# Synchronisation of the prologue's PSUM evacuation between the Scalar and Vector engines in a fused GAT + GIN residual-layernorm kernel

A Trainium2 kernel in raw Bass, reviewed for correctness before it was run.

## The reference

~~~python
import numpy as np
import jax
import jax.numpy as jnp
def _softmax(x, axis=-1):
    return jax.nn.softmax(x, axis=axis)
def _gelu(x):
    return jax.nn.gelu(x, approximate=True)
def _silu(x):
    return jax.nn.silu(x)
def _sigmoid(x):
    return jax.nn.sigmoid(x)
def _layernorm(x, axis=-1, eps=1e-05):
    m = jnp.mean(x, axis=axis, keepdims=True)
    v = jnp.var(x, axis=axis, keepdims=True)
    return (x - m) / jnp.sqrt(v + eps)
def _scatter_add(tgt, idx, src, axis=0):
    return tgt.at[idx].add(src)
def _segment_sum(src, seg, n):
    return jax.ops.segment_sum(src, seg, n)
kernel_name = 'mk_adj_resnorm_d2_adj_r2_29b0ca'
def setup_inputs(seed: int=0):
    np.random.seed(seed)
    _w = jnp.asarray
    def _rec_inputs():
        import jax
        import jax.numpy as jnp
        _gk = jax.random.key(seed)
        x = -0.000929 + 1 * jax.random.normal(jax.random.fold_in(_gk, 1), (4096, 128), jnp.float32)
        _a = jax.random.bernoulli(jax.random.fold_in(_gk, 2), 0.000488281, (4096, 4096))
        _a = jnp.logical_or(_a, jnp.swapaxes(_a, -1, -2))
        _a = jnp.logical_or(_a, jnp.eye(4096, dtype=bool))
        _af = _a.astype(jnp.float32)
        adj = _af
        return (x, adj)
    x, adj = _rec_inputs()
    def _L0_gnn_setup():
        import jax, jax.numpy as jnp
        import numpy as np
        N = 2048
        IN_F = 128
        OUT_F = 128
        H = 4
        FH = OUT_F // H
        ALPHA = 0.2
        DENSITY = 0.01
        key = jax.random.key(seed)
        k1, k2, k3, k4 = jax.random.split(key, 4)
        h = jax.random.normal(k1, (N, IN_F), dtype=jnp.float32)
        adj = (jax.random.uniform(k2, (N, N)) < DENSITY).astype(jnp.float32)
        adj = adj.at[jnp.arange(N), jnp.arange(N)].set(1.0)
        W = jax.random.normal(k3, (IN_F, H * FH), dtype=jnp.float32) / np.sqrt(IN_F)
        a = jax.random.normal(k4, (H, 2 * FH), dtype=jnp.float32) * 0.1
        return {'h': h, 'adj': adj, 'W': W, 'a': a}
    _L0_gnn_all = _L0_gnn_setup()
    _L0_gnn_in = {k: v for k, v in _L0_gnn_all.items() if k in ('W', 'a')}
    del _L0_gnn_all
    def _L1_gnn_setup():
        import jax, jax.numpy as jnp
        import numpy as np
        N = 4096
        D = 128
        L = 3
        def _cxin_conv(x, a, eps, W, b):
            ax = a @ x
            h = ax + (1.0 + eps[0]) * ax
            for i in range(L):
                h = jax.nn.relu(h @ W[i].T + b[i])
            return h
        key = jax.random.key(seed)
        ks = jax.random.split(key, 8)
        s = 1.0 / np.sqrt(D)
        return {'x1': jax.random.normal(ks[0], (N, D), jnp.float32), 'x2': jax.random.normal(ks[1], (N, D), jnp.float32), 'G1': jax.random.uniform(ks[2], (N, N), jnp.float32), 'G2': jax.random.uniform(ks[3], (N, N), jnp.float32), 'eps1': jnp.zeros((1,), jnp.float32), 'eps2': jnp.zeros((1,), jnp.float32), 'W1': jax.random.normal(ks[4], (L, D, D), jnp.float32) * s, 'b1': jnp.zeros((L, D), jnp.float32), 'W2': jax.random.normal(ks[5], (L, D, D), jnp.float32) * s, 'b2': jnp.zeros((L, D), jnp.float32), 'Wm': jax.random.normal(ks[6], (D, 2 * D), jnp.float32) * (1.0 / np.sqrt(2 * D)), 'bm': jnp.zeros((D,), jnp.float32)}
    _L1_gnn_all = _L1_gnn_setup()
    _L1_gnn_in = {k: v for k, v in _L1_gnn_all.items() if k in ('x2', 'eps1', 'eps2', 'W1', 'b1', 'W2', 'b2', 'Wm', 'bm')}
    del _L1_gnn_all
    return {'x': x, 'adj': adj, 'L0_gnn_W': _L0_gnn_in['W'], 'L0_gnn_a': _L0_gnn_in['a'], 'L1_gnn_x2': _L1_gnn_in['x2'], 'L1_gnn_eps1': _L1_gnn_in['eps1'], 'L1_gnn_eps2': _L1_gnn_in['eps2'], 'L1_gnn_W1': _L1_gnn_in['W1'], 'L1_gnn_b1': _L1_gnn_in['b1'], 'L1_gnn_W2': _L1_gnn_in['W2'], 'L1_gnn_b2': _L1_gnn_in['b2'], 'L1_gnn_Wm': _L1_gnn_in['Wm'], 'L1_gnn_bm': _L1_gnn_in['bm']}
def reference(x, adj, L0_gnn_W, L0_gnn_a, L1_gnn_x2, L1_gnn_eps1, L1_gnn_eps2, L1_gnn_W1, L1_gnn_b1, L1_gnn_W2, L1_gnn_b2, L1_gnn_Wm, L1_gnn_bm):
    import jax
    import jax.numpy as jnp
    def _L0_gnn_ref(h, adj, W, a):
        import jax, jax.numpy as jnp
        import numpy as np
        N = 2048
        IN_F = 128
        OUT_F = 128
        H = 4
        FH = OUT_F // H
        ALPHA = 0.2
        DENSITY = 0.01
        n = h.shape[0]
        hp = (h @ W).reshape(n, H, FH)
        a_src, a_dst = (a[:, :FH], a[:, FH:])
        s = jnp.einsum('nhf,hf->hn', hp, a_src)
        d = jnp.einsum('nhf,hf->hn', hp, a_dst)
        e = jax.nn.leaky_relu(s[:, :, None] + d[:, None, :], ALPHA)
        e = jnp.where(adj[None, :, :] > 0, e, -jnp.inf)
        attn = jax.nn.softmax(e, axis=2)
        out = jnp.einsum('hij,jhf->ihf', attn, hp).reshape(n, H * FH)
        return jax.nn.elu(out)
    def _L1_gnn_ref(x1, x2, G1, G2, eps1, eps2, W1, b1, W2, b2, Wm, bm):
        import jax, jax.numpy as jnp
        import numpy as np
        N = 4096
        D = 128
        L = 3
        def _cxin_conv(x, a, eps, W, b):
            ax = a @ x
            h = ax + (1.0 + eps[0]) * ax
            for i in range(L):
                h = jax.nn.relu(h @ W[i].T + b[i])
            return h
        out1 = _cxin_conv(x1, G1, eps1, W1, b1)
        out2 = _cxin_conv(x2, G2, eps2, W2, b2)
        merged = jnp.concatenate((out1, out2), axis=1)
        return merged @ Wm.T + bm
    x = _layernorm(x + _L0_gnn_ref(x, adj, L0_gnn_W, L0_gnn_a), axis=-1)
    x = _layernorm(x + _L1_gnn_ref(x, L1_gnn_x2, adj, adj, L1_gnn_eps1, L1_gnn_eps2, L1_gnn_W1, L1_gnn_b1, L1_gnn_W2, L1_gnn_b2, L1_gnn_Wm, L1_gnn_bm), axis=-1)
    return x
_drawn_inputs = setup_inputs
def setup_inputs(seed=0):
    import zlib
    import numpy as np
    out = dict(_drawn_inputs(seed))
    spreads = {'L1_gnn_b1': (0.0, 0.1), 'L1_gnn_b2': (0.0, 0.1), 'L1_gnn_bm': (0.0, 0.1)}
    factors = {}
    for name, (base, spread) in spreads.items():
        noise = np.random.default_rng([zlib.crc32(name.encode()), seed]).standard_normal(out[name].shape)
        drawn = base * np.exp(spread * noise) if base else spread * noise
        out[name] = jnp.asarray(drawn.astype(out[name].dtype))
    for name, factor in factors.items():
        out[name] = (out[name] * factor).astype(out[name].dtype)
    return out
~~~

## The kernel before

This version failed with a data race:

~~~text
PsumBankConflict: PSUM bank conflict (core 0): Activation READ(ps) and the earlier DVE READ(ps) both use PSUM bank 0, partitions 0-31, and nothing orders them: the earlier instruction is DVE instruction #5 and engine Activation is only synchronized with DVE instructions through #4. Two engines may not access one 2048-byte PSUM bank within the same 32-partition quadrant at the same time, reads included and whether or not their bytes overlap (here partitions 0-127 on DVE and 0-127 on Activation): the bank is one single-ported RAM per partition and the hardware does not arbitrate. On trn2 the NEFF runs to completion and NRT reports TRAINIUM_NC_ERROR_TYPE_PSUM_COLLISION (NRT_EXEC_COMPLETED_WITH_ERR, code 1004), a colliding read can return corrupted data and a colliding Activation or DVE write is mostly dropped; measured for every pairing of a PE write, an Activation read or write and a DVE read or write in one block, clean across quadrants and across banks. Order the two with a semaphore wait, or put them on different banks. (neuron-cc's scheduler fences such pairs, in a pass concourse does not run; Tile serializes the accesses to each PSUM bank.)
Prior Instruction I-4725 : DVE TensorCopy wait:S[pe_pro]>=9 out=[dt.float32@ds_set:[[256, 128], [1, 16]]] in=[dt.float32@ps_set+128:[[4096, 128], [256, 2], [1, 8]]] 
[cut]
~~~

~~~python
from contextlib import ExitStack
import concourse.bass as bass
from concourse import mybir
F32 = mybir.dt.float32
F16 = mybir.dt.float16
F8 = mybir.dt.float8e4
U8 = mybir.dt.uint8
I32 = mybir.dt.int32
ALU = mybir.AluOpType
ACT = mybir.ActivationFunctionType
X = mybir.AxisListType.X
RMAX = bass.bass_isa.ReduceOp.max
P = 128
Q = 32
NB = P // Q
K = 4
FP8_ONE = 56.0
STEP_GAIN = 2.0 ** 60
SPLIT = 2.0 ** 11
HP_TOP = 2.0 ** 13
Y_GAIN = 2.0 ** 10
RING = 4
ACT_STEPS = 10
SLOPE = 0.2
LN_EPS = 1e-5
def gat_gin_resnorm_kernel(nc, x, adj, w, a, x2, eps1, eps2, w1, b1, w2, b2, wm, bm, out):
    N, F = x.shape
    H, FH = a.shape[0], a.shape[1] // 2
    NT = N // P
    NC = NT // K
    CH = K * P
    JB = N // NB
    G = FH + 1
    HB = 4 * G
    ACC = H * HB + H * 2 * G
    BANK0 = 3 * HB
    L = w1.shape[0]
    with ExitStack() as ctx:
        def sb(name, shape, dt):
            return ctx.enter_context(nc.sbuf_tensor(name, shape, dt))
        def sem(name):
            return ctx.enter_context(nc.semaphore(name))
        s_dram = nc.dram_tensor("s_rows", [H, N], F32).ap()
        xs = sb("xs", [P, NT, F], F32)
        gat = sb("gat", [P, NT, F], F32)
        hv = sb("hv", [P, NT, H, HB], F16)
        rows = sb("rows", [P, 2, NB, JB], F32)
        mask = sb("mask", [P, 2, NB * JB], U8)
        maskT = sb("maskT", [P, 2, NC, CH], I32)
        ring = sb("ring", [P, RING, H, CH], I32)
        s_all = sb("s_all", [P, 2, H, CH], F32)
        sums = sb("sums", [P, K, ACC], F32)
        ident = sb("ident", [P, P], F32)
        wext = sb("wext", [P, F + 2 * H], F32)
        ds = sb("ds", [P, NT, 2 * H], F32)
        dneg = sb("dneg", [P, NT, H], F32)
        dbig = sb("dbig", [P, NT, H], F32)
        uw = sb("uw", [P, 2, NT, H], F32)
        top = sb("top", [P, H + 1], F32)
        topall = sb("topall", [P, H + 1], F32)
        hscale = sb("hscale", [P, 1], F32)
        rden = sb("rden", [P, K, H], F32)
        x2top = sb("x2top", [P, 4], F32)
        wt = sb("wt", [P, 2 * L + 2, P], F32)
        bias = sb("bias", [P, 2 * L], F32)
        bm_all = sb("bm_all", [P, F], F32)
        gain = sb("gain", [P, 2], F32)
        eps_all = sb("eps_all", [P, 2], F32)
        mean = sb("mean", [P, NT], F32)
        var = sb("var", [P, NT], F32)
        std = sb("std", [P, NT], F32)
        rstd = sb("rstd", [P, NT], F32)
        ps = ctx.enter_context(nc.psum_tensor("ps", [P, 8, 512], F32))
        flat_ring = ring[:].rearrange("p r h i -> p (r h i)").bitcast(F32)
        xT = flat_ring[:, 0:N]
        wraw = flat_ring[:, N:N + (2 * L + 2) * P].rearrange("p (l n) -> p l n", n=P)
        t_a = flat_ring[:, 0:NT * F].rearrange("p (t f) -> p t f", f=F)
        t_b = flat_ring[:, NT * F:2 * NT * F].rearrange("p (t f) -> p t f", f=F)
        s_rows = s_all[:].rearrange("p r h i -> p (r h i)")[0:H, :]
        flat_sums = sums[:].rearrange("p t n -> p (t n)")
        part = flat_sums[:, 0:2 * NT * G].rearrange("p (r t g) -> p r t g", r=2, g=G)
        a_all = flat_sums[:, 2 * NT * G:2 * NT * G + H * 2 * FH].rearrange("p (h f) -> p h f", h=H)
        vz = flat_sums[:, ACC * K - 2 * NT * H:ACC * K].rearrange("p (q t h) -> p q t h", q=2, h=H)
        yx = hv[:].rearrange("p t h n -> p (t h n)")[:, 0:4 * NT * F].rearrange(
            "p (q t f) -> p q t f", q=4, f=F)
        hid = s_all[:].rearrange("p r h i -> p (r h) i")
        res = flat_sums[:, 0:3 * K * F].rearrange("p (r k f) -> p r k f", r=3, f=F)
        ring8 = ring[:].rearrange("p r h i -> p (r h i)").bitcast(U8).rearrange(
            "p (r h i k) -> p r h i k", r=RING, h=H, k=K)
        ringf8 = ring[:].rearrange("p r h i -> p (r h i)").bitcast(F8).rearrange(
            "p (r h i k) -> p r h i k", r=RING, h=H, k=K)
        maskTf8 = maskT[:].rearrange("p r c i -> p (r c i)").bitcast(F8).rearrange(
            "p (r c i k) -> p r c i k", r=2, c=NC, k=K)
        x_v = x.rearrange("(b c w k) f -> b w c (k f)", b=NB, c=NC, w=Q)
        x2_v = x2.rearrange("(b c w k) f -> b w c (k f)", b=NB, c=NC, w=Q)
        out_v = out.rearrange("(b c w k) f -> c b w (k f)", b=NB, c=NC, w=Q)
        adj_v = adj.rearrange("(B c w k) (b j) -> c k b w B j", B=NB, c=NC, w=Q, b=NB)
        s_v = s_dram.rearrange("h (c i) -> c h i", i=CH)
        x_landed = sem("x_landed")
        w_landed = sem("w_landed")
        gin_w_landed = sem("gin_w_landed")
        x2_landed = sem("x2_landed")
        adj_landed = [sem(f"adj_landed{r}") for r in range(2)]
        s_stored = sem("s_stored")
        s_landed = [sem(f"s_landed{r}") for r in range(2)]
        out_stored = sem("out_stored")
        ident_zero = sem("ident_zero")
        ident_ready = sem("ident_ready")
        topall_ready = sem("topall_ready")
        wext_ready = sem("wext_ready")
        pe_pro = sem("pe_pro")
        act_pro = sem("act_pro")
        dve_pro = sem("dve_pro")
        chain = sem("chain")
        vz_ready = sem("vz_ready")
        uw_ready = sem("uw_ready")
        exp_ready = sem("exp_ready")
        part_ready = sem("part_ready")
        first_ready = sem("first_ready")
        rest_ready = sem("rest_ready")
        second_ready = sem("second_ready")
        masked = sem("masked")
        turned = sem("turned")
        act_steps = sem("act_steps")
        dve_steps = sem("dve_steps")
        b_ready = sem("b_ready")
        b_used = sem("b_used")
        acc_done = sem("acc_done")
        act_evac = sem("act_evac")
        dve_evac = sem("dve_evac")
        g_chain = sem("g_chain")
        den_ready = sem("den_ready")
        rden_ready = sem("rden_ready")
        combined = sem("combined")
        neg_ready = sem("neg_ready")
        elu_exp = sem("elu_exp")
        cent_ready = sem("cent_ready")
        sq_ready = sem("sq_ready")
        var_ready = sem("var_ready")
        std_ready = sem("std_ready")
        y_ready = sem("y_ready")
        y_first = sem("y_first")
        y_second = sem("y_second")
        x2_top = sem("x2_top")
        x2_topall = sem("x2_topall")
        x2_scale = sem("x2_scale")
        x2_first = sem("x2_first")
        x2_second = sem("x2_second")
        gin_done = sem("gin_done")
        hid_ready = sem("hid_ready")
        mlp_done = sem("mlp_done")
        merged = sem("merged")
        sum_ready = sem("sum_ready")
        o_sq = sem("o_sq")
        o_var = sem("o_var")
        o_std = sem("o_std")
        o_ready = sem("o_ready")
        passed = sem("passed")
        def wait(eng, s, value):
            if not isinstance(value, int) or value > 0:
                eng.wait_ge(s, value)
        def wait_apart(eng, counts):
            for q, v in counts:
                wait(eng, q, v)
            eng.sem_inc(passed, 1)
        def attention_chunks(eng, chunk):
            chunk(0, 0)
            with eng.Fori(0, (NC - 2) // 2) as i:
                chunk(i * 2 + 1, 1)
                chunk(i * 2 + 2, 0)
            chunk(NC - 1, 1)
        steps = [(k, h) for k in range(K) for h in range(H)]
        act_share, dve_share = steps[:ACT_STEPS], steps[ACT_STEPS:]
        block = ctx.enter_context(nc.Block())
        @block.sync
        def _(sp):
            sp.dma_start(wext[:, 0:F], w).then_inc(w_landed, 16)
            sp.dma_start(a_all, a.partition_broadcast(P)).then_inc(w_landed, 16)
            for b in range(NB):
                sp.dma_start(xs[b * Q:(b + 1) * Q, :, :].rearrange("p (c k) f -> p c (k f)", k=K),
                             x_v[b]).then_inc(x_landed, 16)
            def load_chunk(n, c):
                for t in range(K):
                    wait(sp, masked, n * K + t - 1)
                    for b in range(NB):
                        sp.dma_start(rows[b * Q:(b + 1) * Q, t % 2, :, :],
                                     adj_v[c, t, b]).then_inc(adj_landed[t % 2], 16)
            for l in range(L):
                sp.dma_start(wraw[:, l, :], w1[l]).then_inc(gin_w_landed, 16)
                sp.dma_start(wraw[:, L + l, :], w2[l]).then_inc(gin_w_landed, 16)
            sp.dma_start(wraw[:, 2 * L:2 * L + 2, :],
                         wm.rearrange("o (q i) -> o q i", q=2)).then_inc(gin_w_landed, 16)
            with nc.allow_non_contiguous_dma("a bias per partition"):
                sp.dma_start(bias[:, 0:L], b1.rearrange("l f -> f l")).then_inc(gin_w_landed, 16)
                sp.dma_start(bias[:, L:2 * L], b2.rearrange("l f -> f l")).then_inc(gin_w_landed, 16)
            sp.dma_start(bm_all[:], bm.partition_broadcast(P)).then_inc(gin_w_landed, 16)
            sp.dma_start(eps_all[:, 0:1], eps1.partition_broadcast(P)).then_inc(gin_w_landed, 16)
            sp.dma_start(eps_all[:, 1:2], eps2.partition_broadcast(P)).then_inc(gin_w_landed, 16)
            load_chunk(0, 0)
            with sp.Fori(1, NC) as n:
                load_chunk(n, n)
            with sp.Fori(0, NC) as n:
                load_chunk(n + NC, n)
        @block.gpsimd
        def _(pool):
            pool.memset(ident[:], 0.0).then_inc(ident_zero, 1)
            pool.wait_ge(ident_zero, 1)
            pool.affine_select(out=ident[:], in_=ident[:], compare_op=ALU.not_equal, fill=1.0, base=0,
                               pattern=[[-1, P]], channel_multiplier=1).then_inc(ident_ready, 1)
            pool.wait_ge(dve_pro, NC + NC)
            pool.dma_start(s_dram, s_rows).then_inc(s_stored, 16)
            pool.wait_ge(dve_pro, NC + NC + 1)
            pool.partition_all_reduce(topall[:], top[:], P, RMAX).then_inc(topall_ready, 1)
            pool.wait_ge(s_stored, 16)
            for n in range(2):
                pool.dma_start(s_all[:, n, :, :], s_v[n].partition_broadcast(P)).then_inc(s_landed[n], 16)
            def load_s(n, par):
                pool.wait_ge(act_steps, (n - 1) * NC)
                pool.wait_ge(dve_steps, (n - 1) * NC)
                pool.dma_start(s_all[:, par, :, :],
                               s_v[n].partition_broadcast(P)).then_inc(s_landed[par], 16)
            def combine(n, last=False):
                o = sums[:].rearrange("p t n -> p t n")
                full = o[:, :, 0:H * HB].rearrange("p t (h q g) -> p t h q g", h=H, q=4)
                az = o[:, :, H * HB:ACC].rearrange("p t (h q g) -> p t h q g", h=H, q=2)
                base = n * 4
                pool.wait_ge(act_evac, n * K + K)
                pool.wait_ge(dve_evac, n * K + K)
                for t in range(K):
                    last = pool.tensor_tensor(full[:, t, :, 2:4, :], az[:, t, :, :, :],
                                              full[:, t, :, 2:4, :], ALU.subtract)
                last.then_inc(g_chain, 1)
                wait_apart(pool, [(g_chain, base + 1)])
                for t in range(K):
                    last = pool.tensor_scalar(full[:, t, :, 1:4:2, :], full[:, t, :, 1:4:2, :],
                                              1.0 / SPLIT, None, ALU.mult)
                last.then_inc(g_chain, 1)
                pool.wait_ge(g_chain, base + 2)
                for t in range(K):
                    last = pool.tensor_tensor(full[:, t, :, 0:4:2, :], full[:, t, :, 0:4:2, :],
                                              full[:, t, :, 1:4:2, :], ALU.add)
                last.then_inc(g_chain, 1)
                pool.wait_ge(g_chain, base + 3)
                for q in range(2):
                    last = pool.tensor_tensor(
                        full[:, :, :, 2 * q, :], full[:, :, :, 2 * q, :],
                        uw[:, q, bass.ds(n * K, K), :].unsqueeze(3).to_broadcast([P, K, H, G]), ALU.mult)
                last.then_inc(g_chain, 1)
                pool.wait_ge(g_chain, base + 4)
                pool.tensor_tensor(full[:, :, :, 0, :], full[:, :, :, 0, :], full[:, :, :, 2, :],
                                   ALU.add).then_inc(den_ready, 1)
                pool.wait_ge(den_ready, n + 1)
                pool.wait_ge(rden_ready, n + 1)
                pool.tensor_tensor(
                    gat[:, bass.ds(n * K, K), :].rearrange("p t (h g) -> p t h g", h=H),
                    full[:, :, :, 0, 0:FH],
                    rden[:].unsqueeze(3).to_broadcast([P, K, H, FH]), ALU.mult).then_inc(combined, 1)
            pool.wait_ge(uw_ready, 2)
            with pool.Fori(0, (NC - 2) // 2) as i:
                combine(i * 2)
                load_s(i * 2 + 2, 0)
                combine(i * 2 + 1)
                load_s(i * 2 + 3, 1)
            combine(NC - 2)
            combine(NC - 1)
            pool.wait_ge(b_used, NC * NC)
            for b in range(NB):
                pool.dma_start(t_b[b * Q:(b + 1) * Q, :, :].rearrange("p (c k) f -> p c (k f)", k=K),
                               x2_v[b]).then_inc(x2_landed, 16)
            pool.wait_ge(x2_top, 1)
            pool.partition_all_reduce(x2top[:, 1:2], x2top[:, 0:1], P, RMAX).then_inc(x2_topall, 1)
            with pool.Fori(0, NC) as n:
                pool.wait_ge(o_ready, n + 1)
                for b in range(NB):
                    pool.dma_start(out_v[n, b],
                                   res[b * Q:(b + 1) * Q, 2, :, :].rearrange("p k f -> p (k f)")
                                   ).then_inc(out_stored, 16)
                pool.wait_ge(out_stored, (n + 1) * 16 * NB)
        @block.tensor
        def _(pe):
            pe.wait_ge(ident_ready, 1)
            pe.wait_ge(x_landed, 16 * NB)
            for g in range(NC):
                for k in range(K):
                    last = pe.transpose(ps[:, g, k * P:(k + 1) * P], xs[:, g * K + k, :], ident[:])
                last.then_inc(pe_pro, 1)
            pe.wait_ge(wext_ready, 1)
            for g in range(NC):
                pe.wait_ge(act_pro, g + 1)
                if g >= 4:
                    pe.wait_ge(act_pro, NC + g - 4 + 1)
                    pe.wait_ge(dve_pro, g - 4 + 1)
                if g == 0:
                    pe.wait_ge(act_pro, NC)
                for half in range(2):
                    bank = 2 * (g % 4) + half
                    for k in range(2):
                        t = g * K + 2 * half + k
                        last = pe.matmul(ps[:, bank, k * 256:k * 256 + F + 2 * H], xT[:, t * P:(t + 1) * P],
                                         wext[:], start=(k == 0), stop=(k == 1), skip_group_check=True)
                last.then_inc(pe_pro, 1)
            pe.wait_ge(act_pro, 2 * NC)
            pe.wait_ge(dve_pro, NC)
            for g in range(NC):
                pe.matmul(ps[0:H, g, :], wext[:, F + H:F + 2 * H], xT[:, g * CH:(g + 1) * CH],
                          start=True, stop=True).then_inc(pe_pro, 1)
            pe.wait_ge(gin_w_landed, 16 * (2 * L + 6))
            pe.wait_ge(dve_pro, 2 * NC)
            for j in range(2 * L + 2):
                last = pe.transpose(ps[:, j // 4, (j % 4) * P:(j % 4 + 1) * P], wraw[:, j, :], ident[:])
            last.then_inc(pe_pro, 1)
            pe.wait_ge(second_ready, 2 * H)
            pe.wait_ge(act_pro, 2 * NC + 1)
            def attend(n, par):
                for c in range(NC):
                    m = n * NC + c
                    wait_apart(pe, [(b_ready, m + 1)])
                    for t in range(K):
                        if c == 0:
                            wait_apart(pe, [(act_evac, n * K + (t + 1 - K)),
                                            (dve_evac, n * K + (t + 1 - K))])
                        for k in range(K):
                            cols = slice(t * P, (t + 1) * P)
                            for h in range(H):
                                bank, at = (2 * t, h * HB) if h < 3 else (2 * t + 1, 0)
                                mm = pe.matmul(ps[:, bank, at:at + HB], ringf8[:, c % RING, h, cols, k],
                                               hv[:, c * K + k, h, :],
                                               start=(c == 0 and k == 0 and h in (0, 3)),
                                               stop=(c == NC - 1 and k == K - 1), skip_group_check=True)
                            if t == K - 1 and k == K - 1:
                                mm.then_inc(b_used, 1)
                            mm = pe.matmul(ps[:, 2 * t + 1, HB:HB + H * 2 * G], maskTf8[:, par, c, cols, k],
                                           hv[:, c * K + k, :, 2 * G:4 * G],
                                           start=False, stop=(c == NC - 1 and k == K - 1),
                                           skip_group_check=True)
                        if c == NC - 1:
                            mm.then_inc(acc_done, 1)
            attention_chunks(pe, attend)
            def layers(n):
                def layer(l):
                    for q in range(2):
                        pe.wait_ge(hid_ready, n * (2 * L + 2) + 2 * l + q + 1)
                        pe.matmul(ps[:, 4 + q, :], wt[:, q * L + l, :], hid[:, 2 * q + l % 2, :],
                                  start=True, stop=True).then_inc(mlp_done, 1)
                def merge():
                    pe.wait_ge(hid_ready, n * (2 * L + 2) + 2 * L + 2)
                    wait(pe, sum_ready, n)
                    for k in range(K):
                        for q in range(2):
                            mm = pe.matmul(ps[:, 6, k * F:(k + 1) * F],
                                           hid[:, 2 * q + L % 2, k * P:(k + 1) * P], wt[:, 2 * L + q, :],
                                           start=(k == 0 and q == 0), stop=(q == 1), skip_group_check=True)
                    mm.then_inc(merged, 1)
                return [lambda l=l: layer(l) for l in range(L)] + [merge]
            def gather(n, par, before):
                work = layers(before) if before is not None else []
                wait_apart(pe, [(turned, n * K + (NC * K + K))])
                for c in range(NC):
                    if c == 0:
                        wait_apart(pe, [(hid_ready, n * (2 * L + 2) + (2 - 2 * (2 * L + 2)))])
                    for k in range(K):
                        for q in range(4):
                            mm = pe.matmul(ps[:, 2 * par + q // 2, :], yx[:, q, c * K + k, :],
                                           maskTf8[:, par, c, :, k],
                                           start=(c == 0 and k == 0 and q % 2 == 0),
                                           stop=(c == NC - 1 and k == K - 1 and q % 2 == 1))
                    if c == NC - 1:
                        mm.then_inc(gin_done, 1)
                    if work and c % 2 == 1:
                        work.pop(0)()
            pe.wait_ge(y_second, 1)
            pe.wait_ge(x2_second, 1)
            pe.wait_ge(act_evac, NC * K)
            pe.wait_ge(dve_evac, NC * K)
            gather(0, 0, None)
            gather(1, 1, 0)
            with pe.Fori(0, (NC - 2) // 2) as i:
                gather(i * 2 + 2, 0, i * 2 + 1)
                gather(i * 2 + 3, 1, i * 2 + 2)
            for step in layers(NC - 1):
                step()
        @block.scalar
        def _(act):
            for g in range(NC):
                act.wait_ge(pe_pro, g + 1)
                act.activation(xT[:, g * CH:(g + 1) * CH], ps[:, g, :], ACT.Copy).then_inc(act_pro, 1)
            for g in range(NC):
                act.wait_ge(pe_pro, NC + g + 1)
                for half in range(2):
                    t = g * K + 2 * half
                    last = act.activation(
                        gat[:, t:t + 2, :],
                        ps[:, 2 * (g % 4) + half, :].rearrange("p (k n) -> p k n", k=2)[:, :, 0:F], ACT.Copy)
                last.then_inc(act_pro, 1)
            act.wait_ge(exp_ready, 1)
            act.activation(vz[:, 0], ds[:, :, 0:H], ACT.Exp).then_inc(vz_ready, 1)
            act.activation(vz[:, 1], ds[:, :, 0:H], ACT.Exp, scale=SLOPE).then_inc(vz_ready, 1)
            act.wait_ge(exp_ready, 3)
            act.activation(uw[:, 0], uw[:, 0], ACT.Exp).then_inc(uw_ready, 1)
            act.activation(uw[:, 1], uw[:, 1], ACT.Exp, scale=-1.0).then_inc(uw_ready, 1)
            for j in range(2 * H):
                h, q = j // 2, j % 2
                act.wait_ge(part_ready, j + 1)
                act.activation(hv[:, :, h, 2 * q * G:(2 * q + 1) * G], part[:, j % 2],
                               ACT.Copy).then_inc(first_ready, 1)
                act.wait_ge(rest_ready, j + 1)
                act.activation(hv[:, :, h, (2 * q + 1) * G:(2 * q + 2) * G], part[:, j % 2],
                               ACT.Copy, scale=SPLIT).then_inc(second_ready, 1)
            act.wait_ge(pe_pro, 3 * NC + 1)
            act.activation(wt[:].rearrange("p l n -> p (l n)"),
                           ps[:, 0:2, :].rearrange("p b n -> p (b n)"), ACT.Copy).then_inc(act_pro, 1)
            act.wait_ge(act_pro, 2 * NC + 1)
            def evacuate(n):
                wait(act, combined, n)
                for t in range(K):
                    act.wait_ge(acc_done, n * K + (t + 1))
                    act.activation(sums[:, t, 0:BANK0], ps[:, 2 * t, 0:BANK0],
                                   ACT.Copy).then_inc(act_evac, 1)
            def compare(n, par):
                for c in range(NC):
                    m = n * NC + c
                    counts = [(b_used, m + (1 - RING))]
                    if c == 0:
                        counts.append((s_landed[par], (n + (2 - par)) * 8))
                    wait_apart(act, counts)
                    for k, h in act_share:
                        last = act.activation(ringf8[:, c % RING, h, :, k], s_all[:, par, h, :],
                                              ACT.Sigmoid, bias=dbig[:, c * K + k, h:h + 1],
                                              scale=STEP_GAIN, saturate=False)
                    last.then_inc(act_steps, 1)
                    if c == 1 and not (isinstance(n, int) and n == 0):
                        evacuate(n - 1)
            attention_chunks(act, compare)
            evacuate(NC - 1)
            act.wait_ge(neg_ready, 1)
            act.activation(t_a, t_a, ACT.Exp).then_inc(elu_exp, 1)
            act.wait_ge(x2_scale, 1)
            act.activation(yx[:, 2], t_b, ACT.Copy, scale=x2top[:, 2:3]).then_inc(x2_first, 1)
            act.wait_ge(cent_ready, 1)
            act.activation(t_a, xs[:], ACT.Square).then_inc(sq_ready, 1)
            act.wait_ge(var_ready, 1)
            act.activation(std[:], var[:], ACT.Sqrt).then_inc(std_ready, 1)
            act.wait_ge(y_ready, 1)
            act.activation(yx[:, 0], xs[:], ACT.Copy, scale=Y_GAIN).then_inc(y_first, 1)
            def gin_layers(n, par):
                base = n * (2 * L + 2)
                act.wait_ge(gin_done, n + 1)
                for q in range(2):
                    wait(act, merged, n)
                    act.activation(hid[:, 2 * q, :], ps[:, 2 * par + q, :], ACT.Copy,
                                   scale=gain[:, q:q + 1]).then_inc(hid_ready, 1)
                for l in range(L):
                    for q in range(2):
                        act.wait_ge(mlp_done, n * 2 * L + 2 * l + q + 1)
                        act.activation(hid[:, 2 * q + (l + 1) % 2, :], ps[:, 4 + q, :], ACT.Relu,
                                       bias=bias[:, q * L + l:q * L + l + 1]).then_inc(hid_ready, 1)
                act.wait_ge(o_var, n + 1)
                act.activation(std[:, 0:K], var[:, 0:K], ACT.Sqrt).then_inc(o_std, 1)
            with act.Fori(0, NC // 2) as i:
                gin_layers(i * 2, 0)
                gin_layers(i * 2 + 1, 1)
        @block.vector
        def _(dve):
            links = [0]
            def link(ins):
                links[0] += 1
                ins.then_inc(chain, 1)
                dve.wait_ge(chain, links[0])
            dve.wait_ge(w_landed, 32)
            wv = wext[:, 0:F].rearrange("p (h f) -> p h f", h=H)
            for q, at in ((1, F), (0, F + H)):
                link(dve.tensor_tensor(part[:, 0, 0:H, 0:FH], wv, a_all[:, :, q * FH:(q + 1) * FH], ALU.mult))
                last = dve.tensor_reduce(wext[:, at:at + H], part[:, 0, 0:H, 0:FH], X, ALU.add)
                if q == 1:
                    link(last)
            last.then_inc(wext_ready, 1)
            for g in range(NC):
                dve.wait_ge(pe_pro, NC + g + 1)
                for half in range(2):
                    t = g * K + 2 * half
                    last = dve.tensor_copy(
                        ds[:, t:t + 2, :],
                        ps[:, 2 * (g % 4) + half, :].rearrange("p (k n) -> p k n", k=2)[:, :, F:F + 2 * H])
                last.then_inc(dve_pro, 1)
            for g in range(NC):
                dve.wait_ge(pe_pro, 2 * NC + g + 1)
                dve.tensor_copy(s_rows[:, g * CH:(g + 1) * CH], ps[0:H, g, :]).then_inc(dve_pro, 1)
            dve.wait_ge(dve_pro, NC)
            dve.wait_ge(act_pro, 2 * NC)
            dve.tensor_reduce(top[:, 0:H], ds[:, :, 0:H].rearrange("p t h -> p h t"), X, ALU.max)
            dve.tensor_scalar(dneg[:], ds[:, :, 0:H], -1.0, None, ALU.mult)
            link(dve.tensor_scalar(dbig[:], ds[:, :, 0:H], STEP_GAIN, None, ALU.mult))
            dve.tensor_reduce(top[:, H:H + 1], gat[:].rearrange("p t f -> p (t f)"), X, ALU.max,
                              apply_absolute_value=True).then_inc(dve_pro, 1)
            dve.wait_ge(topall_ready, 1)
            dall = topall[:, 0:H].unsqueeze(1).to_broadcast([P, NT, H])
            link(dve.tensor_tensor(ds[:, :, H:2 * H], ds[:, :, H:2 * H], dall, ALU.add))
            dve.tensor_tensor(ds[:, :, 0:H], ds[:, :, 0:H], dall, ALU.subtract).then_inc(exp_ready, 1)
            dve.tensor_scalar(uw[:, 0], ds[:, :, H:2 * H], 1.0 - SLOPE, 0.0, ALU.mult,
                              ALU.min).then_inc(exp_ready, 1)
            dve.tensor_scalar(uw[:, 1], ds[:, :, H:2 * H], 1.0 - SLOPE, 0.0, ALU.mult,
                              ALU.max).then_inc(exp_ready, 1)
            link(dve.tensor_scalar(topall[:, H:H + 1], topall[:, H:H + 1], 1e-30, None, ALU.max))
            link(dve.reciprocal(hscale[:], topall[:, H:H + 1]))
            link(dve.tensor_scalar(gat[:], gat[:], hscale[:, 0:1], None, ALU.mult))
            dve.wait_ge(vz_ready, 2)
            link(dve.tensor_scalar(vz.rearrange("p q t h -> p (q t h)"),
                                   vz.rearrange("p q t h -> p (q t h)"), HP_TOP, None, ALU.mult))
            for j in range(2 * H):
                h, q = j // 2, j % 2
                wait(dve, second_ready, j - 1)
                dve.tensor_copy(part[:, j % 2, :, FH], vz[:, q, :, h])
                dve.tensor_tensor(part[:, j % 2, :, 0:FH], gat[:, :, h * FH:(h + 1) * FH],
                                  vz[:, q, :, h:h + 1].to_broadcast([P, NT, FH]),
                                  ALU.mult).then_inc(part_ready, 1)
                dve.wait_ge(part_ready, j + 1)
                dve.wait_ge(first_ready, j + 1)
                dve.tensor_tensor(part[:, j % 2], part[:, j % 2], hv[:, :, h, 2 * q * G:(2 * q + 1) * G],
                                  ALU.subtract).then_inc(rest_ready, 1)
            def turn(n, par, t):
                s = n * K + t
                dve.wait_ge(adj_landed[t % 2], (n * 2 + (t // 2 + 1)) * 16 * NB)
                wait(dve, turned, s - 1)
                dve.tensor_scalar(mask[:, t % 2, :], rows[:, t % 2, :, :].rearrange("p b j -> p (b j)"),
                                  0.0, FP8_ONE, ALU.is_gt, ALU.mult).then_inc(masked, 1)
                dve.wait_ge(masked, s + 1)
                dve.transpose(
                    maskT[:, par, :, t * P:(t + 1) * P].rearrange("p c (b i) -> p b c i", b=NB),
                    mask[:, t % 2, :].bitcast(I32).rearrange("p (b c w) -> p b c w", b=NB, w=Q)
                ).then_inc(turned, 1)
            for t in range(K):
                turn(0, 0, t)
            def evacuate(n):
                wait(dve, combined, n)
                for t in range(K):
                    dve.wait_ge(acc_done, n * K + (t + 1))
                    dve.tensor_copy(sums[:, t, BANK0:ACC], ps[:, 2 * t + 1, 0:ACC - BANK0]).then_inc(dve_evac, 1)
            def reciprocals(n):
                dve.wait_ge(den_ready, n + 1)
                dve.reciprocal(rden[:], sums[:, :, 0:H * HB].rearrange("p t (h n) -> p t h n", h=H)[:, :, :, FH]
                               ).then_inc(rden_ready, 1)
            def mask_group(n, par, c):
                m = n * NC + c
                dve.wait_ge(act_steps, m + 1)
                dve.wait_ge(dve_steps, m + 1)
                dve.tensor_tensor(ring[:, c % RING], ring[:, c % RING],
                                  maskT[:, par, c:c + 1, :].to_broadcast([P, H, CH]),
                                  ALU.bitwise_and).then_inc(b_ready, 1)
            def compare(n, par):
                first = isinstance(n, int) and n == 0
                for c in range(NC):
                    m = n * NC + c
                    wait(dve, b_used, m + (1 - RING))
                    if c == 0:
                        dve.wait_ge(s_landed[par], (n + (2 - par)) * 8)
                        dve.wait_ge(turned, n * K + K)
                    for k, h in dve_share:
                        last = dve.tensor_scalar(ring8[:, c % RING, h, :, k], s_all[:, par, h, :],
                                                 dneg[:, c * K + k, h:h + 1], FP8_ONE, ALU.is_gt, ALU.mult)
                    last.then_inc(dve_steps, 1)
                    if c > 0:
                        mask_group(n, par, c - 1)
                    if c == 1 and not first:
                        evacuate(n - 1)
                    if c == 4 and not first:
                        reciprocals(n - 1)
                    if c % 2 == 1:
                        if c == 1:
                            wait(dve, acc_done, n * K)
                        turn(n + 1, 1 - par, c // 2)
                mask_group(n, par, NC - 1)
            dve.wait_ge(act_pro, 2 * NC + 1)
            attention_chunks(dve, compare)
            evacuate(NC - 1)
            reciprocals(NC - 1)
            am = topall[:, H:H + 1]
            dve.wait_ge(combined, NC)
            dve.wait_ge(b_used, NC * NC)
            dve.tensor_scalar(t_a, gat[:], am, 0.0, ALU.mult, ALU.min).then_inc(neg_ready, 1)
            link(dve.tensor_scalar(gat[:], gat[:], am, 0.0, ALU.mult, ALU.max))
            link(dve.tensor_tensor(xs[:], xs[:], gat[:], ALU.add))
            dve.wait_ge(x2_landed, 16 * NB)
            dve.tensor_reduce(x2top[:, 0:1], t_b.rearrange("p t f -> p (t f)"), X, ALU.max,
                              apply_absolute_value=True).then_inc(x2_top, 1)
            dve.wait_ge(elu_exp, 1)
            link(dve.scalar_tensor_tensor(out=xs[:], in0=t_a, scalar=-1.0, in1=xs[:],
                                          op0=ALU.add, op1=ALU.add))
            dve.wait_ge(x2_topall, 1)
            link(dve.tensor_scalar(x2top[:, 1:2], x2top[:, 1:2], 1e-30, None, ALU.max))
            link(dve.tensor_scalar(x2top[:, 3:4], x2top[:, 1:2], 1.0 / HP_TOP, None, ALU.mult))
            dve.reciprocal(x2top[:, 2:3], x2top[:, 3:4]).then_inc(x2_scale, 1)
            link(dve.tensor_reduce(mean[:], xs[:], X, ALU.add))
            link(dve.tensor_scalar(mean[:], mean[:], 1.0 / F, None, ALU.mult))
            dve.tensor_tensor(xs[:], xs[:], mean[:].unsqueeze(2).to_broadcast([P, NT, F]),
                              ALU.subtract).then_inc(cent_ready, 1)
            dve.wait_ge(x2_first, 1)
            dve.scalar_tensor_tensor(out=yx[:, 3], in0=t_b, scalar=x2top[:, 2:3], in1=yx[:, 2],
                                     op0=ALU.mult, op1=ALU.subtract).then_inc(x2_second, 1)
            dve.wait_ge(sq_ready, 1)
            link(dve.tensor_reduce(var[:], t_a, X, ALU.add))
            dve.tensor_scalar(var[:], var[:], 1.0 / F, LN_EPS, ALU.mult, ALU.add).then_inc(var_ready, 1)
            dve.wait_ge(std_ready, 1)
            link(dve.reciprocal(rstd[:], std[:]))
            dve.tensor_tensor(xs[:], xs[:], rstd[:].unsqueeze(2).to_broadcast([P, NT, F]),
                              ALU.mult).then_inc(y_ready, 1)
            dve.wait_ge(y_ready, 1)
            dve.wait_ge(y_first, 1)
            dve.scalar_tensor_tensor(out=yx[:, 1], in0=xs[:], scalar=Y_GAIN, in1=yx[:, 0],
                                     op0=ALU.mult, op1=ALU.subtract).then_inc(y_second, 1)
            dve.tensor_scalar(gain[:, 0:1], eps_all[:, 0:1], 2.0, 1.0 / Y_GAIN, ALU.add, ALU.mult)
            dve.tensor_scalar(gain[:, 1:2], eps_all[:, 1:2], 2.0, x2top[:, 3:4], ALU.add, ALU.mult)
            link(dve.tensor_tensor(xs[:], xs[:], bm_all[:].unsqueeze(1).to_broadcast([P, NT, F]), ALU.add))
            def finish(n):
                cen, sq, o = res[:, 0], res[:, 1], res[:, 2]
                at = n * 5
                base = links[0]
                dve.wait_ge(merged, n + 1)
                dve.tensor_tensor(cen, ps[:, 6, :].rearrange("p (k f) -> p k f", k=K),
                                  xs[:, bass.ds(n * K, K), :], ALU.add).then_inc(sum_ready, 1)
                dve.wait_ge(sum_ready, n + 1)
                dve.tensor_reduce(mean[:, 0:K], cen, X, ALU.add).then_inc(chain, 1)
                dve.wait_ge(chain, at + (base + 1))
                dve.tensor_scalar(mean[:, 0:K], mean[:, 0:K], 1.0 / F, None, ALU.mult).then_inc(chain, 1)
                dve.wait_ge(chain, at + (base + 2))
                dve.tensor_tensor(cen, cen, mean[:, 0:K].unsqueeze(2).to_broadcast([P, K, F]),
                                  ALU.subtract).then_inc(chain, 1)
                dve.wait_ge(chain, at + (base + 3))
                dve.tensor_tensor(sq, cen, cen, ALU.mult).then_inc(chain, 1)
                dve.wait_ge(chain, at + (base + 4))
                dve.tensor_reduce(var[:, 0:K], sq, X, ALU.add).then_inc(o_sq, 1)
                dve.wait_ge(o_sq, n + 1)
                dve.tensor_scalar(var[:, 0:K], var[:, 0:K], 1.0 / F, LN_EPS, ALU.mult,
                                  ALU.add).then_inc(o_var, 1)
                dve.wait_ge(o_std, n + 1)
                dve.reciprocal(rstd[:, 0:K], std[:, 0:K]).then_inc(chain, 1)
                dve.wait_ge(chain, at + (base + 5))
                wait(dve, out_stored, n * (16 * NB))
                dve.tensor_tensor(o, cen, rstd[:, 0:K].unsqueeze(2).to_broadcast([P, K, F]),
                                  ALU.mult).then_inc(o_ready, 1)
            def gin_chunk(n, par):
                wait(dve, gin_done, n)
                for t in range(K):
                    turn(n + (NC + 1), 1 - par, t)
                if not (isinstance(n, int) and n == 0):
                    finish(n - 1)
            gin_chunk(0, 0)
            with dve.Fori(0, (NC - 2) // 2) as i:
                gin_chunk(i * 2 + 1, 1)
                gin_chunk(i * 2 + 2, 0)
            finish(NC - 2)
            finish(NC - 1)
_INS = ['x', 'adj', 'L0_gnn_W', 'L0_gnn_a', 'L1_gnn_x2', 'L1_gnn_eps1', 'L1_gnn_eps2', 'L1_gnn_W1',
        'L1_gnn_b1', 'L1_gnn_W2', 'L1_gnn_b2', 'L1_gnn_Wm', 'L1_gnn_bm']
_OUTS = [((4096, 128), 'float32')]
def kernel(**inputs):
    import numpy as _np
    import concourse.bacc as _bacc
    from concourse import mybir as _mybir
    from concourse.bass_utils import run_bass_kernel_spmd as _run
    nc = _bacc.Bacc("TRN2", target_bir_lowering=False, num_devices=1)
    arrays, args = {}, []
    for name in _INS:
        a = _np.ascontiguousarray(inputs[name])
        arrays[f"in_{name}_dram"] = a
        args.append(nc.dram_tensor(f"in_{name}_dram", a.shape, _mybir.dt.from_np(a.dtype), kind="ExternalInput").ap())
    for i, (shape, dtype) in enumerate(_OUTS):
        dt = _mybir.dt.from_np(_np.dtype(dtype))
        args.append(nc.dram_tensor(f"out_{i}_dram", shape, dt, kind="ExternalOutput").ap())
    gat_gin_resnorm_kernel(nc, *args)
    r = _run(nc, [arrays], core_ids=[0])
    got = tuple(r.results[0][f"out_{i}_dram"] for i in range(len(_OUTS)))
    return got[0]
~~~

## The change

The kernel fuses a masked multi-head graph attention layer, a two-branch GIN layer and two residual layernorms, with hand-placed semaphores across all engines. In the prologue each projection group of `x @ [W | W·a]` lands in two PSUM banks. ScalarE copies the feature columns to `gat`, and VectorE copies the score columns to `ds`. The change makes VectorE's score copy of group `g` wait for ScalarE's copy of that group, so the two engines no longer read one bank at the same time.

~~~diff
--- before.py
+++ after.py
@@ -474,9 +474,9 @@
                 if q == 1:
                     link(last)
             last.then_inc(wext_ready, 1)
             for g in range(NC):
-                dve.wait_ge(pe_pro, NC + g + 1)
+                dve.wait_ge(act_pro, NC + g + 1)
                 for half in range(2):
                     t = g * K + 2 * half
                     last = dve.tensor_copy(
                         ds[:, t:t + 2, :],
~~~

## The check

The check is the build for the chip, then a run in the instruction-level simulator with its race detector on. The run must end, and the outputs must be finite and agree with the reference within bounds. The ways it can end:

A. it passes
B. a data race: two accesses to the same memory (SBUF, PSUM or DRAM) that nothing orders, a PSUM bank conflict among them
C. a semaphore race: a wait that different increments can meet, or an increment or clear that is not ordered with a wait and can change what the wait sees
D. deadlock or hang: instructions wait on each other for ever, whether the build finds the cycle, the simulator stops, or the run times out
E. NaN or inf turns up in an output or on the way
F. wrong values: finite, but they differ from the reference by more than the check allows
G. a read of memory that was never written or still holds another tile's data, or an access out of bounds
H. the build refuses the kernel: no space, an operand or instruction that the hardware rules do not allow, or a check of the builder such as low-precision accumulation
I. the chip stops the program with an error

## The review, before the run

Sizes: NT=32, K=4, NC=8, CH=512, G=33, HB=132, ACC=792, BANK0=396.

**Changed wait.** `act_pro` reaches 8 after the `xT` copies, then gains one per group, so `act_pro >= NC + g + 1` means both ScalarE halves of group g are done. ScalarE itself waited for `pe_pro >= NC+g+1`, so VectorE is still ordered behind the matmuls. Reuse is covered. PE group g+4 waits for `dve_pro >= g+1`, and ScalarE's next read of those banks waits for that PE group. There is no cycle, because PE group g needs only group g-4 from either reader. The reported bank conflict is closed.

**Rest of the prologue.** The `s` matmuls wait for `act_pro 2*NC` and `dve_pro NC`. The weight transposes wait for `dve_pro 2*NC` and for 12 DMAs (192), which matches the 12 issued. Only then does ScalarE read banks 0 and 1. Safe.

**Attention PSUM.** ScalarE evacuates bank 2t and VectorE bank 2t+1. PE's first write of the next chunk waits for both evacuation counts for that t. Start flags fall on h=0 (bank 2t) and h=3 (bank 2t+1). The other column groups find cleared bits and overwrite, as the Trainium skill's PSUM page describes. Safe.

**Ring, masks and scores.**
- Ring reuse waits for `b_used >= m-3`.
- `maskT` reuse waits for `acc_done n*K`, later for `gin_done n`.
- `rows` reuse waits for `masked`, and `mask` reuse for `turned s-1`.
- `adj_landed` gains 64 per load, with one load per parity in flight.
- `s_landed` steps by 16 and its waits evaluate to 16, 16, 32, 32 and so on.

**Combine.** `g_chain` gains 4 per chunk against `base = n*4`. `rden` and `sums` are released by `combined`. Safe.

**GIN PSUM and `hid`.** Gather uses banks 0–3, the layers 4–5 and the merge 6. Reuse waits for `hid_ready (n-2)*8+2`, the next `hid_ready`, and `sum_ready n`. Per chunk, `hid_ready` gains 8, `mlp_done` 6 and `chain` 5, all matching the waits. No deadlock appears: `finish(n-1)` needs the merge inside `gather(n)`, whose masks were turned earlier.

**Values.** The permutation `(b c w k)`, the 32×32 transposes, the hi/lo fp16 split and the factor (2+eps)/gain agree with the reference. The space budget and operand rules are unaffected by a changed wait.

**Least trusted: `gain`.** VectorE publishes `yx[:, 1]` with `.then_inc(y_second, 1)`. Only afterwards does it write `dve.tensor_scalar(gain[:, 0:1], ...)` and `gain[:, 1:2]`, neither with an increment.

The reader is ScalarE, in `gin_layers(0)`: `scale=gain[:, q:q+1]`. Its waits there are `gin_done >= 1` and `merged >= 0`, and the second orders nothing.

`gin_done` 1 comes from `gather(0)`. Before it PE waits for:
- `y_second 1` and `x2_second 1`;
- `act_evac 32` and `dve_evac 32`;
- `turned >= 0*4 + 36`.

`turned` reaches 36 in `compare(7)`: 4 initial turns plus 8×4. That is long before the `gain` writes. ScalarE's own last wait on VectorE was `y_ready`, which is also earlier.

The `link` on `xs += bm_all` after `gain` is awaited only by VectorE. The turns in `gin_chunk(0)` are awaited by `gather(1)`, not `gather(0)`.

So ScalarE is synchronised with VectorE only through the `y_second` instruction, and both `gain` writes lie past it. In time the write very likely lands first, because `gather(0)` runs 128 matmuls. Values would then be right, but no semaphore expresses that order. The earlier report counts synchronisation by instruction ("only synchronized with DVE instructions through #4"), and such a detector should flag this SBUF read after write. The Trainium skill's overview says the engines are ordered only through semaphores.

Other late-phase operands are ordered: `bias` and `bm_all` through `gin_w_landed` and PE, and `x2top` through `x2_scale` and `link`. `std`, `var` and `rstd` are covered by `o_var`, `o_std` and `chain`.

Chances: A 23%, B 67%, C 2%, D 2%, E 1%, F 2%, G 1%, H 1%, I 1%.

Forecast: B.

## The result

The version failed with a data race.

~~~text
RaceCondition: Single-core race (core 0)
READ(gain) without proper synchronization with prior op WRITE(gain) which is DVE instruction #642, but this READ is only synchronized with DVE instructions through #641.
Prior Instruction I-5477 : DVE TensorScalarPtr out=[dt.float32@gain_set:[[2, 128], [1, 1]]] in=[dt.float32@eps_all_set:[[2, 128], [1, 1]], 2, 0.0009765625] op0=AluOpType.add reverse0=False op1=AluOpType.mult reverse1=False apply_transpose=False is_tensor_scalar_addr=False is_scalar_tensor_tensor=False is_tensor_tensor_scan=False negate_second_output=False 
Current Instruction I-4642 : ACT Activation wait:S[merged]>=R[Activation_tmp_4636] out=[dt.float32@s_all_set:[[4096, 128], [1, 512]]] in=[dt.float32@ps_set:[[4096, 128], [1, 512]], 0, dt.float32@gain_set:[[2, 128], [1, 1]], 0] func=ActivationFunctionType.Copy  update:S[hid_ready]++1
~~~

## The repair

A later version passed the same check. Against the failing version:

~~~diff
--- before.py
+++ after.py
@@ -603,17 +603,19 @@
             link(dve.reciprocal(rstd[:], std[:]))
             dve.tensor_tensor(xs[:], xs[:], rstd[:].unsqueeze(2).to_broadcast([P, NT, F]),
                               ALU.mult).then_inc(y_ready, 1)
+            dve.wait_ge(gin_w_landed, 16 * (2 * L + 6))
+            dve.tensor_scalar(gain[:, 0:1], eps_all[:, 0:1], 2.0, 1.0 / Y_GAIN, ALU.add, ALU.mult)
+            dve.tensor_scalar(gain[:, 1:2], eps_all[:, 1:2], 2.0, x2top[:, 3:4], ALU.add, ALU.mult)
             dve.wait_ge(y_ready, 1)
             dve.wait_ge(y_first, 1)
             dve.scalar_tensor_tensor(out=yx[:, 1], in0=xs[:], scalar=Y_GAIN, in1=yx[:, 0],
                                      op0=ALU.mult, op1=ALU.subtract).then_inc(y_second, 1)
-            dve.tensor_scalar(gain[:, 0:1], eps_all[:, 0:1], 2.0, 1.0 / Y_GAIN, ALU.add, ALU.mult)
-            dve.tensor_scalar(gain[:, 1:2], eps_all[:, 1:2], 2.0, x2top[:, 3:4], ALU.add, ALU.mult)
             link(dve.tensor_tensor(xs[:], xs[:], bm_all[:].unsqueeze(1).to_broadcast([P, NT, F]), ALU.add))
             def finish(n):
                 cen, sq, o = res[:, 0], res[:, 1], res[:, 2]
                 at = n * 5
                 base = links[0]
+                wait(dve, o_ready, n)
                 dve.wait_ge(merged, n + 1)
                 dve.tensor_tensor(cen, ps[:, 6, :].rearrange("p (k f) -> p k f", k=K),
                                   xs[:, bass.ds(n * K, K), :], ALU.add).then_inc(sum_ready, 1)
~~~

## Which parts matter

Each of these was run through the same check:

- only the part of the repair at lines 606 to 606 (from `dve.wait_ge(y_ready, 1)`) of the failing version: failed with a data race ("RaceCondition: Single-core race (core 0) / WRITE(gain) without proper synchronization with prior op WRITE(gain) which is DVE instruction #641, but this WRITE is only synchronized with DVE instructions through #640. / Prior Instruction I-5475 : DVE TensorScalarPtr wait:S[gin_w_landed]>=192 out=[dt.float32@gain_set:[[2, 128], [1, 1]]] in=[dt.float32@eps_all_set:[[2, 128], [1, 1]], 2, 0.0009765625] op0=AluOpType.add reverse0=False op1=AluOpType.mult reverse1=False apply_transpose=False is_tensor_scalar_addr=False is_scalar_tensor_tensor=False is_tensor_tens")
- only the part of the repair at lines 610 to 611 (from `dve.tensor_scalar(gain[:, 0:1], eps_all[:, 0:1], 2.0, 1.0 / Y_GAIN, AL`) of the failing version: read memory that it had not written, or went out of bounds ("RuntimeError: Attempt to read data for sbuf tensor gain (id: 29) accessed memory that's uninitialized")
- only the part of the repair at lines 617 to 617 (from `dve.wait_ge(merged, n + 1)`) of the failing version: failed with a data race, as before
- the repair without its part at lines 606 to 606 (from `dve.wait_ge(y_ready, 1)`) of the failing version: read memory that it had not written, or went out of bounds ("RuntimeError: Attempt to read data for sbuf tensor gain (id: 29) accessed memory that's uninitialized")
- the repair without its part at lines 610 to 611 (from `dve.tensor_scalar(gain[:, 0:1], eps_all[:, 0:1], 2.0, 1.0 / Y_GAIN, AL`) of the failing version: failed with a data race ("RaceCondition: Single-core race (core 0) / WRITE(gain) without proper synchronization with prior op WRITE(gain) which is DVE instruction #641, but this WRITE is only synchronized with DVE instructions through #640. / Prior Instruction I-5475 : DVE TensorScalarPtr wait:S[gin_w_landed]>=192 out=[dt.float32@gain_set:[[2, 128], [1, 1]]] in=[dt.float32@eps_all_set:[[2, 128], [1, 1]], 2, 0.0009765625] op0=AluOpType.add reverse0=False op1=AluOpType.mult reverse1=False apply_transpose=False is_tensor_scalar_addr=False is_scalar_tensor_tensor=False is_tensor_tens")
- the repair without its part at lines 617 to 617 (from `dve.wait_ge(merged, n + 1)`) of the failing version: failed with a data race ("RaceCondition: Single-core race (core 0) / WRITE(sums) without proper synchronization with prior op READ(sums) which is DVE instruction #754, but this WRITE is only synchronized with DVE instructions through #753. / Prior Instruction I-5692 : DVE TensorTensor wait:S[out_stored]>=R[DVE_tmp_5689] out=[dt.float32@sums_set+1024:[[3168, 128], [1, 512]]] in=[dt.float32@sums_set:[[3168, 128], [1, 512]], dt.float32@rstd_set:[[32, 128], [1, 4], [0, 128]]] op=AluOpType.mult  update:S[o_ready]++1")

## Why

**The reported race.** VectorE publishes the GIN operand with `.then_inc(y_second, 1)` and only afterwards runs `dve.tensor_scalar(gain[:, 0:1], eps_all[:, 0:1], 2.0, 1.0 / Y_GAIN, ALU.add, ALU.mult)` and its `gain[:, 1:2]` twin, neither with an increment. The reader is ScalarE in `gin_layers`, through `scale=gain[:, q:q+1]`.

The tool's prior instruction carries the constants 2 and 0.0009765625, which is 1/`Y_GAIN`. So #642 is the write of `gain[:, 0:1]`, and #641 is the `y_second` instruction just before it. ScalarE learns of #641 by this path: PE waits for `y_second`, runs `gather(0)` and increments `gin_done`, and ScalarE waits for `gin_done`. Nothing on the path reaches #642. The printed wait on `merged` is zero in the first chunk.

By the code only chunk 0 is exposed. `gather(1)` waits for `turned` 40, and the turns in `gin_chunk(0)` that supply counts 37 to 40 follow the `gain` writes.

The change under review is not at fault. The earlier version stopped at DVE instruction #5. This run went on to #642, and no bank conflict was reported.

**The move of the `gain` writes.** The repair computes `gain` before the instruction that increments `y_second`, so the existing wait now covers both writes. That is a real ordering, not a silenced check. The runs show that both halves are needed:
- Adding the early writes but keeping the old ones gives a write-after-write race on `gain`. The late write is ordered only through #640, the `y_ready` instruction.
- Deleting the old writes alone leaves `gain` uninitialised when read.

**A second, hidden race.** The repair without `wait(dve, o_ready, n)` still fails, now on `sums`. `res` is a view of `sums`, and `cen` is `res[:, 0]`. A `finish` ends by reading `cen` in the multiply that increments `o_ready`. The next `finish` writes `cen` first.

Counting places it. In the repaired order the early `gain` write is #641, as the part run prints, so `y_second` is #643 and the `bm_all` add is #644. Four turns of two instructions in `gin_chunk(0)` end at #652. Each further `gin_chunk` adds eight turn instructions and nine in `finish`. Six of them give 652 + 6·17 = 754, the last multiply of `finish(5)`.

Inside the loop the turns between two `finish` calls carry waits on `masked`, which order the later write. After the loop `finish(NC - 2)` follows `finish(5)` with no turn between. VectorE's last wait on itself is then for `chain`, raised by the reciprocal at #753, just as the tool says. The new wait on `o_ready` closes this. The failing version has the same lines but stopped earlier.

**What looks unneeded.** `dve.wait_ge(gin_w_landed, 16 * (2 * L + 6))` was run only together with the early writes. By the code, `eps_all` is already ordered: PE waits for `gin_w_landed`, ScalarE for PE, and VectorE for `act_pro` at `2 * NC + 1`. The failing version read `eps_all` without complaint. The repair without this line is not run.

## On a chip

No run on a chip is shown. By the code, ScalarE would scale chunk 0 with a stale `gain` only if all 128 matmuls of `gather(0)` finished before both [P, 1] VectorE writes had landed; that is unlikely, but no semaphore excludes it. For the `cen` reuse, the Trainium skill's VectorE page reports stale same-engine reads after writes when there is no wait, but gives no measurement for a write after a read, so harm there is not settled.

## The review in hindsight

The review chose B and named the exact race. The deciding step was to ask which VectorE instruction ScalarE's waits reach: "ScalarE is synchronised with VectorE only through the `y_second` instruction, and both `gain` writes lie past it." It also ruled out the other possible paths by number, showing that `turned` 36 comes too early and that the turns in `gin_chunk(0)` are awaited by `gather(1)`, not by `gather(0)`.

There is one real flaw. Its closing list says "`std`, `var` and `rstd` are covered by `o_var`, `o_std` and `chain`" and never mentions `cen`. The run without the `o_ready` wait shows that its reuse is unordered.

Setting the last line of `finish`, which reads `cen`, against the first instruction of the next would have shown it. The calls `finish(NC - 2)` and `finish(NC - 1)` stand after the loop with no turn just before them, and nothing on VectorE waited for `o_ready`.

## What to carry to other kernels

For each small operand that one compute engine writes for another, find the compute instruction whose increment the reader's chain of waits reaches, and check that every write of the operand comes at or before it; a write just after the increment is not ordered by it, however early it runs. When a buffer is reused on one engine, check the pair of calls after a loop as well, because waits inside the loop body may have been the only ordering. A race report names the first fault only, so a repair may uncover another behind it.
